# A change to a kernel

A Trainium2 kernel in raw Bass. Each change is traced through the code before it is run; then its result is given, and at the end why.

## The inputs

The reference program's inputs, by name, type and shape:

~~~text
x: float32 [3125, 48]
src: int32 [100000]
dst: int32 [100000]
edge_attr_40: float32 [100000, 40]
edge_type_8: int32 [100000]
edge_weight: float32 [100000]
edge_weight1: float32 [100000, 1]
node_type_119: int32 [3125]
node_vec: float32 [3125]
L0_gnn_Wq: float32 [4, 48, 48]
L0_gnn_gq: float32 [4, 48]
L0_gnn_bq: float32 [4, 48]
L0_gnn_Wk: float32 [4, 48, 48]
L0_gnn_gk: float32 [4, 48]
L0_gnn_bk: float32 [4, 48]
L0_gnn_Wm: float32 [4, 48, 48]
L0_gnn_Wu: float32 [4, 96, 48]
L0_gnn_go: float32 [4, 48]
L0_gnn_bo: float32 [4, 48]
L0_gnn_F1W: float32 [40, 48]
L0_gnn_F1b: float32 [48]
L0_gnn_F2W: float32 [48, 48]
L0_gnn_F2b: float32 [48]
L0_gnn_gn: float32 [48]
L0_gnn_bn: float32 [48]
L0_gnn_emb: float32 [119, 32]
L0_gnn_adapt: float32 [32, 32]
L3_gnn_weight1: float32 [8, 48, 48]
L3_gnn_weight2: float32 [8, 48, 48]
L3_gnn_bias1: float32 [48]
L3_gnn_bias2: float32 [48]
~~~

## The kernel

This version passes the check below. Parts that the changes do not touch are left out, as marked.

~~~python
import math
from contextlib import ExitStack
import numpy as np
import concourse.bass as bass
import concourse.mybir as mybir
F32 = mybir.dt.float32
BF16 = mybir.dt.bfloat16
F16 = mybir.dt.float16
I32 = mybir.dt.int32
ALU = mybir.AluOpType
ACT = mybir.ActivationFunctionType
X = mybir.AxisListType.X
P = 128
N = 3125
E = 100000
H = 48
# ... lines 17 to 20 left out
NB = -(-N // P)
TAIL = N - (NB - 1) * P
EP = 125
ET = E // EP
PAIRS = NB * NB
# ... lines 26 to 36 stand in the diff
SW = H + 1
SPB = 10
class Chain:
    def __init__(self, engine, sem, base=0):
        self.engine, self.sem, self.base, self.n = engine, sem, base, 0
    def note(self, instruction):
        self.n += 1
        instruction.then_inc(self.sem, 1)
    def step(self, instruction):
        self.note(instruction)
        self.engine.wait_ge(self.sem, self.base + self.n)
def sort_edges(nc, mem, io):
    KT = 20
    RT = 8
# ... lines 51 to 53 left out
    FR = 12
    with ExitStack() as ctx:
        def sb(name, shape, dt):
            return ctx.enter_context(nc.sbuf_tensor(name, shape, dt))
        def ps(name, shape, dt=F32):
            return ctx.enter_context(nc.psum_tensor(name, shape, dt))
        def sem(name):
            return ctx.enter_context(nc.semaphore(name))
        sblk = sb("sblk", [EP, ET], F32)
        dblk = sb("dblk", [EP, ET], F32)
        key = sb("key", [EP, ET], F16)
# ... lines 65 to 69 left out
        def sb(name, shape, dt):
            return inner.enter_context(nc.sbuf_tensor(name, shape, dt))
# ... lines 72 to 80 left out
        turn = sb("turn", [EP, ET], F32)
        fill = sb("fill", [P, FR, RW], F32)
# ... lines 83 to 91 left out
        before = sb("before", [NB, 1], F32)
        base = sb("base", [NB, NB], F32)
        earlier = sb("earlier", [NB, NB], F32)
# ... lines 95 to 97 left out
        s_in = sem("s_in")
        s_fill = sem("s_fill")
        s_filled = sem("s_filled")
        s_const = sem("s_const")
        s_dve = sem("s_dve")
# ... lines 103 to 111 left out
        def inner_ps(name, shape, dt=F32):
# ... lines 113 to 116 left out
        TS = [(0, 512), (512, 512), (1024, T - 1024)]
        with nc.Block() as block:
            @block.sync
            def _(sp):
                for tile, name in ((src_i, "src"), (dst_i, "dst"), (typ_i, "edge_type_8")):
# ... lines 122 to 128 stand in the diff
                sp.wait_ge(s_filled, 16 * (T // FR))
            @block.gpsimd
            def _(pool):
                nc.gpsimd.memset(fill[:], 0.0).then_inc(s_fill, 1)
# ... lines 133 to 138 stand in the diff
                nc.gpsimd.iota(iota_t[:], [[1, T]], base=0, channel_multiplier=0,
                               allow_small_or_imprecise_dtypes=True).then_inc(s_const, 1)
                nc.gpsimd.memset(zero_n[:], 0.0).then_inc(s_const, 1)
            @block.scalar
            def _(act):
                act.wait_ge(s_turn, 1)
                nc.scalar.activation(sine, turn[:], ACT.Sin, scale=SIN_SCALE).then_inc(s_sine, 1)
# ... lines 146 to 152 left out
            def _(pe):
                def count(i, first=False):
# ... lines 155 to 166 left out
                nc.tensor.matmul(psc[0][:, 0:1], mem["upper"][0:NB, 0:NB], rows[:],
                                 start=True, stop=True).then_inc(s_before, 1)
# ... lines 169 to 260 left out
                    ch.step(v.tensor_copy(mem["sblk_t"][:, a:a + w], sb_ps[:, c, 0:w]))
        inner.close()
        def sb(name, shape, dt):
            return ctx.enter_context(nc.sbuf_tensor(name, shape, dt))
        rec = sb("rec", [EP, 2, RT, RW], F32)
# ... lines 266 to 293 left out
        with nc.Block() as block:
# ... lines 295 to 321 left out
            def _(act):
                with act.Fori(0, RSTEPS // 2) as i:
                    for b in range(2):
                        act.wait_ge(s_turned, 2 * i + b + 1)
                        nc.scalar.copy(ohbT[:, b, :, 0:EP], turned[b][:, :, 0:EP]).then_inc(s_evac, 1)
# ... lines 327 to 346 left out
            def _(dve):
                v = nc.vector
                dve.wait_ge(s_zero, 1)
                def places(i, first=False):
                    STEPS = 20
                    for b in range(2):
# ... lines 353 to 355 left out
                        iota = iota25[:].unsqueeze(1).to_broadcast([EP, RT, NB])
# ... lines 357 to 383 left out
                        dve.sem_inc(s_place, 1)
# ... lines 385 to 388 left out
def constants(nc, mem):
    with nc.sbuf_tensor("diff", [P, P], F32) as diff, nc.semaphore("s_diff") as s_diff, \
            nc.semaphore("s_made") as s_made, nc.Block() as block:
        @block.gpsimd
        def _(pool):
            nc.gpsimd.iota(diff[:], [[1, P]], base=0, channel_multiplier=-1,
                           allow_small_or_imprecise_dtypes=True).then_inc(s_diff, 1)
            for name in ("iota",):
                nc.gpsimd.iota(mem[name][:], [[1, P]], base=0, channel_multiplier=0,
                               allow_small_or_imprecise_dtypes=True).then_inc(s_diff, 1)
        @block.vector
        def _(dve):
            dve.wait_ge(s_diff, 2)
            for name in ("ident_bf", "ident_hf", "ident"):
# ... lines 403 to 411 stand in the diff
            return ctx.enter_context(nc.sbuf_tensor(name, shape, dt))
        is_last = sb("is_last", [1, T])
        spare = sb("spare", [1, T])
        real = sb("real", [1, T])
        entry = sb("entry", [1, T])
        dblk = sb("dblk_t", [1, T])
# ... lines 418 to 423 stand in the diff
        where = mem["where"]
        def by_group(row):
            return row[:].rearrange("o (g j) -> o g j", j=G)
        with nc.Block() as block:
            @block.gpsimd
            def _(pool):
                nc.gpsimd.iota(spare[:], [[0, T // SPARE], [1, SPARE]], base=PAIRS, channel_multiplier=0,
                               allow_small_or_imprecise_dtypes=True).then_inc(s_iota, 1)
            @block.vector
            def _(dve):
                v = nc.vector
                ch = Chain(dve, s_tab)
                ch.note(v.memset(where[:], 0))
                ch.note(v.memset(mem["keep"][:, 0:1], 0.0))
# ... lines 438 to 443 stand in the diff
                dve.wait_ge(s_iota, 1)
                ch.step(v.tensor_tensor(entry[:], pair, spare[:], ALU.subtract))
                ch.step(v.tensor_tensor(entry[:], entry[:], real[:], ALU.mult))
                ch.step(v.tensor_tensor(entry[:], entry[:], spare[:], ALU.add))
                ch.step(v.tensor_copy(mem["entry"][:], entry[:]))
                ch.step(v.scalar_tensor_tensor(dblk[:], mem["sblk_t"][0:1, :], -float(NB), pair, ALU.mult, ALU.add))
# ... lines 450 to 462 left out
def load_records(nc, mem, engine, rec, s_rec, s_free, i, first):
    for b in range(2):
        if not first:
            engine.wait_ge(s_free, 2 * i + b - 1)
        engine.dma_start(rec[:, b], mem["REC_G"][bass.ds(2 * i + b, 1)].rearrange("g p w -> p (g w)")
                         ).then_inc(s_rec[b], 16)
def adjacency(nc, mem):
    with ExitStack() as ctx:
        def sb(name, shape, dt=F32):
            return ctx.enter_context(nc.sbuf_tensor(name, shape, dt))
        def ps(name, shape, dt=F32):
            return ctx.enter_context(nc.psum_tensor(name, shape, dt))
        def sem(name):
            return ctx.enter_context(nc.semaphore(name))
        rec = sb("a_rec", [P, 2, G * RW])
# ... lines 478 to 482 left out
        sums = [ps(f"a_sums{b}", [P, G, 2 * P]) for b in range(2)]
# ... lines 484 to 494 left out
        with nc.Block() as block:
            @block.gpsimd
            def _(pool):
                load_records(nc, mem, pool, rec, s_rec, s_hot, 0, True)
                with pool.Fori(1, HALF) as i:
                    load_records(nc, mem, pool, rec, s_rec, s_hot, i, False)
# ... lines 501 to 553 left out
            def _(dve):
# ... lines 555 to 572 left out
                def add_up(i, b, first=False):
# ... lines 574 to 576 left out
                    for j in range(G):
                        t = i * (2 * G) + b * G + j
                        slot = b * G + j
# ... lines 580 to 591 left out
def scratch(nc):
    def dram(name, shape, dt=F32):
        return nc.dram_tensor(name, shape, dt, kind="Internal").ap()
    mem = {}
    mem["REC"] = dram("REC", [T * P, RW])
    mem["REC_G"] = mem["REC"].rearrange("(g p r) w -> g p (r w)", p=P, r=G)
    mem["OHT"] = dram("OHT", [NG, P, G * 2 * P], BF16)
    mem["H2"] = dram("H2", [NB * P, RELS * H])
# ... lines 600 to 606 stand in the diff
class Room:
    def __init__(self, nc, ctx, prefix):
        self.nc, self.ctx, self.prefix, self.sems = nc, ctx, prefix, []
        ctx.callback(self.clear)
    def sb(self, name, shape, dt=F32):
        return self.ctx.enter_context(self.nc.sbuf_tensor(self.prefix + name, shape, dt))
    def ps(self, name, shape, dt=F32):
        return self.ctx.enter_context(self.nc.psum_tensor(self.prefix + name, shape, dt))
    def sem(self, name):
        self.sems.append(self.nc.alloc_semaphore(self.prefix + name))
        return self.sems[-1]
# ... lines 618 to 640 stand in the diff
    return ap.unsqueeze(2).to_broadcast([P, NB, w])
def per_feature(ap):
    return ap.unsqueeze(1).to_broadcast([P, NB, H])
# ... lines 644 to 652 left out
        self.count = 0
def norm(nc, dve, ch, sc, out, x, g=None, b=None):
    wide = g is None
    down = 2.0 ** -32 if wide else 1.0
    most = float(np.finfo(np.float32).max) * down * down
# ... lines 658 to 667 left out
    v.tensor_scalar(sc.var[:], sc.var[:], 1.0 / H, 1e-5 * down * down, ALU.mult, ALU.add).then_inc(sc.s_var, 1)
# ... lines 669 to 677 left out
def norm_root(nc, act, sc, n):
    act.wait_ge(sc.s_var, n)
    nc.scalar.activation(sc.root[:], sc.var[:], ACT.Sqrt).then_inc(sc.s_root, 1)
def in_thirds(v, ch, table, row, at, width, x, rest):
    w = x.shape[-1]
    parts = [table[:].rearrange("p (c r) -> p c r", r=row)[:, :, k * width + at:k * width + at + w] for k in range(3)]
    ch.step(v.tensor_copy(parts[0], x))
    ch.step(v.tensor_tensor(rest, x, parts[0], ALU.subtract))
    ch.step(v.tensor_copy(parts[1], rest))
    ch.step(v.tensor_tensor(parts[2], rest, parts[1], ALU.subtract))
# ... lines 688 to 694 left out
def copy_turned(nc, act, xT, w, banks, s_turned, s_copied):
    for q in range(-(-NB // 4)):
        n = min(4, NB - 4 * q) * P
        act.wait_ge(s_turned, q + 1)
        nc.scalar.copy(xT[0:w, 4 * q * P:4 * q * P + n], banks[q % 2][0:w, 0:n]).then_inc(s_copied, 1)
QUADS = -(-NB // 4)
def start_nodes(nc, mem, io):
    for name, shape, dt in (("h", [P, NB, H], F32), ("x", [P, NB, H], F32), ("mult", [P, NB], F32),
# ... lines 703 to 710 stand in the diff
        z = room.sb("z", [P, NB], I32)
        ei = room.sb("ei", [P, NB, GD])
        eiT = room.sb("eiT", [GD, NB * P])
        gd = room.sb("gd", [P, NB, 81])
        rest = room.sb("rest", [P, NB, 81])
# ... lines 716 to 718 left out
        s_turned, s_copied, s_ej, s_dve, s_clip, s_log = (
            room.sem(n) for n in ("s_turned", "s_copied", "s_ej", "s_dve", "s_clip", "s_log"))
# ... lines 721 to 759 left out
            def _(act):
                act.wait_ge(s_clip, 1)
                nc.scalar.activation(mem["logm"][:], clipped[:], ACT.Ln).then_inc(s_log, 1)
                copy_turned(nc, act, eiT, GD, banks, s_turned, s_copied)
# ... lines 764 to 780 left out
                v.tensor_scalar(clipped[:], mem["mult"][:], 1.0, None, ALU.max).then_inc(s_clip, 1)
                dve.wait_ge(s_x, 32)
                ch.note(v.tensor_tensor(gd[:, :, 0:H], mem["x"][:], per_node(mem["mult"][:], H), ALU.mult))
                ch.note(v.tensor_copy(gd[:, :, 80], mem["mult"][:]))
# ... lines 785 to 793 left out
    most = {0: (NB - 1) * DW, G: (NB - 1) * SW3}.get(first, 3 * 512 - SW)
    _, values = nc.values_load_multi_w_load_instructions(
        mem["where"][0:1, bass.ds(n, 1), first:first + count].rearrange("o g k -> o (g k)"),
        engines=[nc.tensor.engine], min_val=0, max_val=most,
        skip_runtime_bounds_check_because="tile_tables works them out from blocks below NB")
    return values
def gather(nc, mem, out, hot, table, at, width, w):
    for k in range(3):
        last = nc.tensor.matmul(out, hot, mem[table][:, k * width:][:, bass.ds(at, w)], start=(k == 0), stop=(k == 2))
    return last
def zero_sums(nc, mem, sums, last_sem):
    for c in range(3):
        last = nc.tensor.matmul(sums[:, c, 0:SPB * SW], mem["nothing"][:], mem["zeros"][:], start=True, stop=False,
                                skip_group_check=True)
    return last
def add_sums(nc, sums, at, hot, msg):
    flat = sums[:].rearrange("p c w -> p (c w)")
    return nc.tensor.matmul(flat[:, bass.ds(at, SW)], hot, msg, start=False, stop=False, skip_group_check=True)
def read_sums(nc, v, ch, mem, sums):
    for c in range(3):
        n = min(SPB, NB - c * SPB)
        ch.step(v.tensor_copy(mem["sums"][:, c * SPB:c * SPB + n], sums[:, c, 0:n * SW].rearrange(
            "p (c w) -> p c w", w=SW)))
# ... lines 817 to 828 left out
        room = Room(nc, ctx, "g_")
        rec = room.sb("rec", [P, 2, G * RW])
        hot = room.sb("hot", [P, 2, G * 2 * P], BF16)
        eaT = room.sb("eaT", [RBF, 2, G * P])
        act_t = room.sb("act_t", [H + 1, 2, G * P])
        oh = room.sb("oh", [P, 2, G, P])
        msg = room.sb("msg", [P, 2, G, SW])
# ... lines 836 to 843 left out
        s_in = [room.sem(f"s_in{b}") for b in range(2)]
        s_eat, s_eac, s_z, s_silu, s_gate, s_got, s_msg, s_agg, s_dve, s_tick, s_one = (
            room.sem(n) for n in ("s_eat", "s_eac", "s_z", "s_silu", "s_gate", "s_got", "s_msg", "s_agg", "s_dve",
                                  "s_tick", "s_one"))
        eat = room.ps("eat", [RBF, G * P])
        zp = room.ps("zp", [H, G * P])
        got = [room.ps(f"got{b}", [P, G, 113]) for b in range(2)]
        gate = room.ps("gate", [P, G, H])
        sums = room.ps("sums", [P, 3, 512])
        def r3(b):
            return rec[:, b].rearrange("p (j w) -> p j w", w=RW)
# ... lines 855 to 858 left out
            def _(sp):
                sp.dma_start(f1w[:], io["L0_gnn_F1W"]).then_inc(s_w, 16)
                sp.dma_start(f1b[:], io["L0_gnn_F1b"].rearrange("(p o) -> p o", o=1)).then_inc(s_w, 16)
                sp.dma_start(f2w[0:H], io["L0_gnn_F2W"]).then_inc(s_w, 16)
                sp.dma_start(f2w[H:H + 1], io["L0_gnn_F2b"].rearrange("(o f) -> o f", o=1)).then_inc(s_w, 16)
                in_turns(sp, [(load_groups(nc, sp, mem, rec, hot, s_in, s_msg, s_got), 0)])
# ... lines 865 to 911 left out
                def add(n, b, first):
                    pe.wait_ge(s_msg, n + 1)
                    at = places(nc, pe, mem, n, G + 1, 1)
                    for j in range(G):
                        last = add_sums(nc, sums, at[0], oh[:, b, j], msg[:, b, j])
                    last.then_inc(s_agg, 1)
# ... lines 918 to 930 left out
                    ch.note(v.tensor_tensor(oh[:, b], mem["iota"][:].unsqueeze(1).to_broadcast([P, G, P]),
                                            r3(b)[:, :, SL:SL + 1].to_broadcast([P, G, P]), ALU.is_equal))
# ... lines 933 to 948 left out
def after_gate(nc, mem):
    with ExitStack() as ctx:
        room = Room(nc, ctx, "ag_")
        total = room.sb("total", [P, NB])
        s_dve = room.sem("s_dve")
        sc = NormScratch(room)
        with nc.Block() as block:
            @block.scalar
            def _(act):
                norm_root(nc, act, sc, 1)
# ... lines 959 to 962 left out
                ch.step(v.tensor_scalar(total[:], mem["sums"][:, :, H], 1e-8, None, ALU.max))
# ... lines 964 to 967 left out
def attention_tables(nc, mem, io, layer):
    with ExitStack() as ctx:
        room = Room(nc, ctx, f"t{layer}_")
        hT = room.sb("hT", [H, NB * P])
        w = room.sb("w", [H, 2 * H])
        rows = room.sb("rows", [P, 4, H])
# ... lines 974 to 979 stand in the diff
        qk = room.ps("qk", [P, 5, 512])
        with nc.Block() as block:
            @block.sync
            def _(sp):
                sp.dma_start(w[:, 0:H], io["L0_gnn_Wq"][layer]).then_inc(s_w, 16)
                sp.dma_start(w[:, H:2 * H], io["L0_gnn_Wk"][layer]).then_inc(s_w, 16)
                for k, name in enumerate(("gq", "bq", "gk", "bk")):
                    sp.dma_start(rows[:, k], io["L0_gnn_" + name][layer].partition_broadcast(P)).then_inc(s_w, 16)
            @block.scalar
            def _(act):
                copy_turned(nc, act, hT, H, banks, s_turned, s_copied)
                norm_root(nc, act, sc, 1)
                norm_root(nc, act, sc, 2)
# ... lines 993 to 1002 left out
            def _(dve):
# ... lines 1004 to 1006 left out
                ch.step(v.tensor_copy(kk[:, :, H], mem["logm"][:]))
                dve.wait_ge(s_qk, 1)
                dve.wait_ge(s_w, 96)
                for c in range(5):
# ... lines 1011 to 1194 stand in the diff
        hT = room.sb("hT", [H, NB * P])
        mT = room.sb("mT", [H, NB * P])
        aT = room.sb("aT", [H, NB * P])
# ... lines 1198 to 1202 left out
        s_w, s_dve, s_turned, s_copied, s_turned2, s_copied2, s_mean, s_m, s_mc, s_z = (
            room.sem(n) for n in ("s_w", "s_dve", "s_turned", "s_copied", "s_turned2", "s_copied2", "s_mean", "s_m",
                                  "s_mc", "s_z"))
        sc = NormScratch(room)
# ... lines 1207 to 1209 left out
        with nc.Block() as block:
            @block.sync
            def _(sp):
                sp.dma_start(wm[:], io["L0_gnn_Wm"][layer]).then_inc(s_w, 16)
                sp.dma_start(wu[:], io["L0_gnn_Wu"][layer].rearrange("(k p) n -> p k n", p=H)).then_inc(s_w, 16)
# ... lines 1215 to 1247 left out
                ch.step(v.tensor_scalar(den[:], mem["sums"][:, :, H], 1e-10, None, ALU.add))
                ch.step(v.reciprocal(den[:], den[:]))
                v.tensor_tensor(mean[:], mem["sums"][:, :, 0:H], per_node(den[:], H), ALU.mult).then_inc(s_mean, 1)
# ... lines 1251 to 1261 left out
        room = Room(nc, ctx, f"r{k}_")
        s_dve = room.sem("s_dve")
        sc = NormScratch(room)
        with nc.Block() as block:
            @block.scalar
            def _(act):
                norm_root(nc, act, sc, 1)
            @block.vector
            def _(dve):
                ch = Chain(dve, s_dve)
                ch.step(nc.vector.tensor_tensor(mem["x"][:], mem["x"][:], add, ALU.add))
                norm(nc, dve, ch, sc, out, mem["x"][:])
def propagate(nc, mem, half, steps, degrees):
    SLOTS = 5
# ... lines 1276 to 1278 left out
        room = Room(nc, ctx, f"p{half}_")
        block_row = room.sb("row", [P, SLOTS, NB * P])
        f = room.sb("f", [P, NB, H])
        first = room.sb("first", [P, NB, H])
        got = room.sb("got", [P, NB, H])
# ... lines 1284 to 1287 left out
        s_used, s_f, s_acc, s_dve, s_deg, s_root, s_start = (
            room.sem(n) for n in ("s_used", "s_f", "s_acc", "s_dve", "s_deg", "s_root", "s_start"))
# ... lines 1290 to 1307 left out
                        nc.tensor.matmul(acc[:, c, 0:SPB * SW], mem["nothing"][:], mem["zeros"][:], start=True,
                                         stop=False, skip_group_check=True)
# ... lines 1310 to 1321 left out
            def _(act):
                if degrees:
                    act.wait_ge(s_deg, 1)
                    nc.scalar.activation(root[:], deg[:], ACT.Sqrt).then_inc(s_root, 1)
# ... lines 1326 to 1376 left out
        room = Room(nc, ctx, "q_")
# ... lines 1378 to 1444 left out
        room = Room(nc, ctx, "l_")
        rec = room.sb("rec", [P, 2, G * RW])
        row = room.sb("row", [P, 2, G, H])
        oh = room.sb("oh", [P, 2, G, P])
        msg = room.sb("msg", [P, 2, G, SW])
        s_in = [room.sem(f"s_in{b}") for b in range(2)]
        s_got = [room.sem(f"s_got{b}") for b in range(2)]
        s_msg, s_agg, s_dve, s_zero, s_tick = (room.sem(n) for n in ("s_msg", "s_agg", "s_dve", "s_zero", "s_tick"))
        sums = room.ps("sums", [P, 3, 512])
        table = mem["H2"].rearrange("n (r w) -> (n r) w", w=H)
        def r3(b):
            return rec[:, b].rearrange("p (j w) -> p j w", w=RW)
# ... lines 1457 to 1460 left out
            def _(sp):
                in_turns(sp, [(load_groups(nc, sp, mem, rec, None, s_in, s_msg, None), 0)])
# ... lines 1463 to 1478 left out
                def add(n, b, first):
                    pe.wait_ge(s_msg, n + 1)
                    at = places(nc, pe, mem, n, 2 * G, G)
                    for j in range(G):
                        last = add_sums(nc, sums, at[j], oh[:, b, j], msg[:, b, j])
                    last.then_inc(s_agg, 1)
# ... lines 1485 to 1496 left out
                    ch.note(v.tensor_tensor(oh[:, b], mem["iota"][:].unsqueeze(1).to_broadcast([P, G, P]),
                                            r3(b)[:, :, DL:DL + 1].to_broadcast([P, G, P]), ALU.is_equal))
# ... lines 1499 to 1506 left out
def finish(nc, mem, io, out):
    with ExitStack() as ctx:
        room = Room(nc, ctx, "f_")
        b2 = room.sb("b2", [P, H])
        result = room.sb("result", [P, NB, H])
        s_w, s_dve, s_done, s_out = (room.sem(n) for n in ("s_w", "s_dve", "s_done", "s_out"))
        sc = NormScratch(room)
        body = (NB - 1) * P
        with nc.Block() as block:
            @block.sync
            def _(sp):
                sp.dma_start(b2[:], io["L3_gnn_bias2"].partition_broadcast(P)).then_inc(s_w, 16)
                sp.wait_ge(s_done, 1)
                sp.dma_start(out[0:body].rearrange("(c p) f -> p c f", p=P), result[:, 0:NB - 1]).then_inc(s_out, 16)
                sp.dma_start(out[body:N], result[0:TAIL, NB - 1]).then_inc(s_out, 16)
                sp.wait_ge(s_out, 32)
            @block.scalar
            def _(act):
                norm_root(nc, act, sc, 1)
            @block.vector
            def _(dve):
# ... lines 1528 to 1533 left out
                dve.sem_inc(s_done, 1)
def gnn_stack(nc, io, out):
    mem = scratch(nc)
# ... lines 1537 to 1540 left out
    start_nodes(nc, mem, io)
    gate_pass(nc, mem, io)
# ... lines 1543 to 1551 stand in the diff
    residual_norm(nc, mem, mem["x"][:], mem["h"][:], 1)
    propagate(nc, mem, 1, 10, 0)
# ... lines 1554 to 1574 left out
~~~

## The check

Each version is built for the chip and then run in the instruction-level simulator with its race detector on. The run must end, and the outputs must be finite and agree with the reference within bounds. A version can fail by a data race, a semaphore race, a deadlock, NaN or inf, wrong values, a read of memory that it has not written, or a refusal by the build. The simulator fills memory that was never written with NaN and refuses most reads of bytes that still belong to an earlier tile.

## Change 1, to the kernel above

~~~diff
--- before.py
+++ after.py
@@ -26,11 +26,12 @@
 G = 4
 T = -(-(E // P + PAIRS + (G - 1) * NB) // (2 * G)) * (2 * G)
 NG = T // G
+PAD = 49
 CW, W1, W2, W3, NORM, SL, DL, GIDX = 50, 51, 52, 53, 54, 55, 56, 57
 RW = 58
 META = RW - CW
-BIG = 1e30
-DW = 243
+BIG = 2.0 ** 100
+DW = 294
 SW3 = 147
 SPARE = 2 * G
 WHERE = 12
@@ -122,7 +123,7 @@
                     sp.dma_start(tile[:], io[name].rearrange("(p t) -> p t", p=EP)).then_inc(s_in, 16)
                 sp.dma_start(wt[:], io["edge_weight"].rearrange("(p t) -> p t", p=EP)).then_inc(s_in, 16)
                 sp.dma_start(nrm[:], io["edge_weight1"].rearrange("(p t) o -> p (t o)", p=EP)).then_inc(s_in, 16)
-                sp.wait_ge(s_fill, 3)
+                sp.wait_ge(s_fill, 4)
                 whole = mem["REC"].rearrange("(p k r) w -> p k r w", p=P, r=FR)
                 for k in range(T // FR):
                     sp.dma_start(whole[:, k], fill[:]).then_inc(s_filled, 16)
@@ -133,6 +134,7 @@
                 pool.wait_ge(s_fill, 1)
                 nc.gpsimd.memset(fill[:, :, SL:SL + 1], -1.0).then_inc(s_fill, 1)
                 nc.gpsimd.memset(fill[:, :, DL:DL + 1], -1.0).then_inc(s_fill, 1)
+                nc.gpsimd.memset(fill[:, :, PAD:PAD + 1], -BIG).then_inc(s_fill, 1)
                 nc.gpsimd.iota(iota25[:], [[1, NB]], base=0, channel_multiplier=0,
                                allow_small_or_imprecise_dtypes=True).then_inc(s_const, 1)
                 nc.gpsimd.memset(ones_n[:], 1.0).then_inc(s_const, 1)
@@ -403,9 +405,11 @@
                 nc.vector.tensor_scalar(mem[name][:], diff[:], 0.0, None, ALU.is_equal).then_inc(s_made, 1)
             nc.vector.tensor_scalar(mem["upper"][:], diff[:], 0.0, None, ALU.is_gt).then_inc(s_made, 1)
             nc.vector.tensor_scalar(mem["lower"][:], diff[:], 0.0, None, ALU.is_lt).then_inc(s_made, 1)
-            dve.wait_ge(s_made, 5)
+            nc.vector.tensor_scalar(mem["apart"][:], diff[:], 0.0, -BIG, ALU.not_equal, ALU.mult).then_inc(s_made, 1)
+            dve.wait_ge(s_made, 6)
 def tile_tables(nc, mem):
-    for name, shape, dt in (("keep", [P, T], F32), ("entry", [1, T], I32), ("where", [1, NG, WHERE], I32)):
+    for name, shape, dt in (("keep", [P, T], F32), ("entry", [1, T], I32), ("where", [1, NG, WHERE], I32),
+                            ("goes_on", [P, NG], F32), ("fresh", [P, NG], F32), ("last", [1, NB], I32)):
         mem[name] = nc.alloc_sbuf_tensor("m_" + name, shape, dt)
     with ExitStack() as ctx:
         def sb(name, shape, dt=F32):
@@ -418,6 +422,8 @@
         sblk = sb("sblk_c", [1, T])
         sums_at = sb("sums_at", [1, T])
         bank = sb("bank", [1, T])
+        upto = sb("upto", [1, NB, NG])
+        groups = sb("groups", [1, NB])
         s_iota = ctx.enter_context(nc.semaphore("s_iota"))
         s_tab = ctx.enter_context(nc.semaphore("s_tab"))
         pair = mem["pair"][0:1, :]
@@ -438,6 +444,14 @@
                 ch.note(v.tensor_tensor(mem["keep"][:, 1:T], mem["pair"][:, 1:T], mem["pair"][:, 0:T - 1],
                                         ALU.is_equal))
                 ch.note(v.memset(is_last[:], 0.0))
+                sblk_g = mem["sblk_t"][:].rearrange("p (g j) -> p g j", j=G)[:, :, 0]
+                ch.note(v.memset(mem["goes_on"][:, 0:1], 0.0))
+                ch.step(v.tensor_tensor(mem["goes_on"][:, 1:NG], sblk_g[:, 1:NG], sblk_g[:, 0:NG - 1], ALU.is_equal))
+                ch.note(v.tensor_scalar(mem["fresh"][:], mem["goes_on"][:], 0.0, -2 * BIG, ALU.is_equal, ALU.mult))
+                ch.step(v.tensor_tensor(upto[:], sblk_g[0:1].unsqueeze(1).to_broadcast([1, NB, NG]),
+                                        mem["iota"][0:1, 0:NB].unsqueeze(2).to_broadcast([1, NB, NG]), ALU.is_le))
+                ch.step(v.tensor_reduce(groups[:], upto[:], X, ALU.add))
+                ch.step(v.tensor_scalar(mem["last"][:], groups[:], 1.0, None, ALU.subtract))
                 ch.step(v.tensor_scalar(sblk[:], mem["sblk_t"][0:1, :], float(NB - 1), None, ALU.min))
                 ch.step(v.tensor_tensor(is_last[:, 0:T - 1], pair[:, 1:T], pair[:, 0:T - 1], ALU.not_equal))
                 ch.step(v.scalar_tensor_tensor(real[:], pair, float(PAIRS), is_last[:], ALU.is_lt, ALU.mult))
@@ -600,7 +614,7 @@
     mem["ADJ"] = dram("ADJ", [PAIRS + SPARE, P, 2 * P])
     for name, shape, dt in (("pair", [P, T], F32), ("sblk_t", [P, T], F32),
                             ("ident_bf", [P, P], BF16), ("ident_hf", [P, P], F16), ("ident", [P, P], F32),
-                            ("upper", [P, P], F32), ("lower", [P, P], F32),
+                            ("apart", [P, P], BF16), ("upper", [P, P], F32), ("lower", [P, P], F32),
                             ("iota", [P, P], F32)):
         mem[name] = nc.alloc_sbuf_tensor("m_" + name, shape, dt)
     return mem
@@ -618,23 +632,27 @@
     def clear(self):
         self.nc.clear_and_free_semaphores(self.sems)
         self.nc.all_engine_barrier()
-def in_turns(engine, stages):
+def in_turns(engine, stages, slots=2):
     most = max(lag for _, lag in stages)
     def turn(n, slot):
         for stage, lag in stages:
             if isinstance(n, int):
                 if 0 <= n - lag < NG:
-                    stage(n - lag, (n - lag) % 2, n - lag < 2)
+                    stage(n - lag, (n - lag) % slots, n - lag < slots)
             else:
-                stage(n - lag, (slot - lag) % 2, False)
-    start = (most + 3) // 2
-    for n in range(2 * start):
-        turn(n, n % 2)
-    with engine.Fori(start, NG // 2) as i:
-        for b in range(2):
-            turn(2 * i + b, b)
+                stage(n - lag, (slot - lag) % slots, False)
+    start = -(-(most + slots) // slots)
+    for n in range(slots * start):
+        turn(n, n % slots)
+    with engine.Fori(start, NG // slots) as i:
+        for b in range(slots):
+            turn(slots * i + b, b)
     for n in range(NG, NG + most):
-        turn(n, n % 2)
+        turn(n, n % slots)
+def loaded(n, slot, each, slots):
+    return each * (n // slots) + each if isinstance(n, int) else (each // slots) * (n - slot) + each
+def past(n, count):
+    return not isinstance(n, int) or n >= count
 def nodes(ap):
     return ap.rearrange("p c w -> p (c w)")
 def per_node(ap, w):
@@ -703,8 +721,7 @@
                             ("logm", [P, NB], F32), ("sums", [P, NB, SW], F32),
                             ("table_d", [P, NB * DW], BF16), ("table_s", [P, NB * SW3], BF16),
                             ("rows", [P, 2 + 2 * LAYERS, H], F32),
-                            ("nothing", [1, P], F32), ("zeros", [1, SPB * SW], F32),
-                            ("scores", [P, T], F32), ("tops", [P, T], F32)):
+                            ("nothing", [1, P], F32), ("zeros", [1, SPB * SW], F32)):
         mem[name] = nc.alloc_sbuf_tensor("m_" + name, shape, dt)
     with ExitStack() as ctx:
         room = Room(nc, ctx, "i_")
@@ -974,6 +991,7 @@
         q = room.sb("q", [P, NB, SW])
         kk = room.sb("kk", [P, NB, SW])
         rest = room.sb("rest", [P, NB, SW])
+        ones = room.sb("ones", [P, NB])
         s_w, s_dve, s_turned, s_copied, s_qk = (room.sem(n) for n in ("s_w", "s_dve", "s_turned", "s_copied", "s_qk"))
         sc = NormScratch(room)
         banks = [room.ps(f"bank{b}", [P, 512]) for b in range(2)]
@@ -1011,184 +1029,182 @@
                     block_qk = qk[:, c, 0:10 * H].rearrange("p (c w) -> p c w", w=2 * H)
                     ch.note(v.tensor_copy(q[:, 5 * c:5 * c + 5, 0:H], block_qk[:, :, 0:H]))
                     ch.step(v.tensor_copy(kk[:, 5 * c:5 * c + 5, 0:H], block_qk[:, :, H:2 * H]))
+                in_thirds(v, ch, mem["table_d"], DW, SW, 2 * SW, mem["h"][:], rest[:, :, 0:H])
+                ch.step(v.memset(ones[:], 1.0))
+                in_thirds(v, ch, mem["table_d"], DW, SW + H, 2 * SW, ones[:].unsqueeze(2), rest[:, :, 0:1])
                 norm(nc, dve, ch, sc, q[:, :, 0:H], q[:, :, 0:H], rows[:, 0], rows[:, 1])
                 norm(nc, dve, ch, sc, kk[:, :, 0:H], kk[:, :, 0:H], rows[:, 2], rows[:, 3])
-                in_thirds(v, ch, mem["table_d"], DW, 0, 81, kk[:], rest[:])
+                in_thirds(v, ch, mem["table_d"], DW, 0, 2 * SW, kk[:], rest[:])
                 in_thirds(v, ch, mem["table_s"], SW3, 0, SW, q[:], rest[:])
-def score_pass(nc, mem, layer):
+def attention_pass(nc, mem, layer):
+    SLOTS = 4
     with ExitStack() as ctx:
         room = Room(nc, ctx, f"s{layer}_")
-        rec = room.sb("rec", [P, 2, G * RW])
-        hot = room.sb("hot", [P, 2, G * 2 * P], BF16)
+        rec = room.sb("rec", [P, SLOTS, G * RW])
+        hot = room.sb("hot", [P, SLOTS, G, 2, P], BF16)
         key = room.sb("key", [P, G, SW])
         prod = room.sb("prod", [P, G, SW])
-        sc = room.sb("sc", [P, 2, G])
-        other = room.sb("other", [P, 2, G, P], BF16)
-        masked = room.sb("masked", [P, 2, G, P])
-        s_in = [room.sem(f"s_in{b}") for b in range(2)]
-        s_got, s_sc, s_masked, s_mt, s_mx, s_dve = (
-            room.sem(n) for n in ("s_got", "s_sc", "s_masked", "s_mt", "s_mx", "s_dve"))
-        got = [room.ps(f"got{b}", [P, 2, G, SW]) for b in range(2)]
+        raw = room.sb("raw", [P, G])
+        sc = room.sb("sc", [P, SLOTS, G])
+        oh = room.sb("oh", [P, SLOTS, G, P])
+        low = room.sb("low", [P, 1])
+        top3 = room.sb("top3", [P, 2, 3], BF16)
+        ref = room.sb("ref", [P, G])
+        diff = room.sb("diff", [P, 2, G])
+        es = room.sb("es", [P, 2, G])
+        msg = room.sb("msg", [P, 2, G, SW])
+        tops = room.sb("tops", [P, NG])
+        parts = room.sb("parts", [P, SW, NG])
+        best = room.sb("best", [P, NG])
+        scale = room.sb("scale", [P, 2, NG])
+        s_in = [room.sem(f"s_in{b}") for b in range(SLOTS)]
+        s_got, s_sc, s_mt, s_top, s_ref, s_diff, s_es, s_msg, s_agg, s_part, s_dve, s_scale, s_exp = (
+            room.sem(n) for n in ("s_got", "s_sc", "s_mt", "s_top", "s_ref", "s_diff", "s_es", "s_msg",
+                                  "s_agg", "s_part", "s_dve", "s_scale", "s_exp"))
+        gotd = [room.ps(f"gotd{b}", [P, G, 2 * SW]) for b in range(SLOTS)]
+        gotq = room.ps("gotq", [P, 2, G, SW])
         mt = [room.ps(f"mt{b}", [P, G, P]) for b in range(2)]
+        small = room.ps("small", [P, 2, SW + 3 * G])
+        gref = small[:, :, SW:SW + 3 * G].rearrange("p b (g k) -> p b g k", k=3)
         def r3(b):
             return rec[:, b].rearrange("p (j w) -> p j w", w=RW)
         with nc.Block() as block:
             @block.sync
             def _(sp):
-                in_turns(sp, [(load_groups(nc, sp, mem, rec, hot, s_in, s_sc, s_got), 0)])
+                def load(n, b, first):
+                    if not first:
+                        sp.wait_ge(s_sc, n - 3)
+                    sp.dma_start(rec[:, b], mem["REC_G"][bass.ds(n, 1)].rearrange("g p w -> p (g w)")
+                                 ).then_inc(s_in[b], 16)
+                    if not first:
+                        sp.wait_ge(s_ref, n - 3)
+                    sp.dma_start(hot[:, b].rearrange("p g k c -> p (g k c)"),
+                                 mem["OHT"][bass.ds(n, 1)].rearrange("g p w -> p (g w)")).then_inc(s_in[b], 16)
+                in_turns(sp, [(load, 0)], SLOTS)
             @block.tensor
             def _(pe):
                 def gathers(n, b, first):
-                    pe.wait_ge(s_in[b], 32 + 32 * (n // 2) if isinstance(n, int) else 16 * (n - b) + 32)
+                    pe.wait_ge(s_in[b], loaded(n, b, 32, SLOTS))
                     if not first:
+                        pe.wait_ge(s_msg, n - 3)
+                    if past(n, 2):
                         pe.wait_ge(s_sc, n - 1)
                     at = places(nc, pe, mem, n, 0, G) + places(nc, pe, mem, n, G, 1)
                     for j in range(G):
-                        gather(nc, mem, got[b][:, 0, j], hot[:, b, 2 * j * P:(2 * j + 1) * P], "table_d", at[j], 81, SW)
-                        last = gather(nc, mem, got[b][:, 1, j], hot[:, b, (2 * j + 1) * P:(2 * j + 2) * P],
-                                      "table_s", at[G], SW, SW)
+                        gather(nc, mem, gotd[b][:, j], hot[:, b, j, 0], "table_d", at[j], 2 * SW, 2 * SW)
+                        last = gather(nc, mem, gotq[:, b % 2, j], hot[:, b, j, 1], "table_s", at[G], SW, SW)
                     last.then_inc(s_got, 1)
-                def turn_masked(n, b, first):
-                    pe.wait_ge(s_masked, n + 1)
-                    if not first:
-                        pe.wait_ge(s_mx, n - 1)
+                def turn_scores(n, b, first):
+                    pe.wait_ge(s_sc, n + 1)
+                    if past(n, 2):
+                        pe.wait_ge(s_top, n - 1)
+                    nc.tensor.matmul(mt[b % 2][:], mem["apart"][:], hot[:, b, :, 1], start=True, stop=False)
                     for j in range(G):
-                        last = nc.tensor.transpose(mt[b][:, j], masked[:, b, j], mem["ident"][:])
+                        last = nc.tensor.matmul(mt[b % 2][:, j], sc[:, b, j:j + 1].to_broadcast([P, P]),
+                                                mem["ident"][:], start=False, stop=(j == G - 1),
+                                                skip_group_check=True)
                     last.then_inc(s_mt, 1)
-                in_turns(pe, [(gathers, 0), (turn_masked, 1)])
-            @block.scalar
-            def _(act):
-                def mask(n, b, first):
-                    act.wait_ge(s_sc, n + 1)
-                    if not first:
-                        act.wait_ge(s_mt, n - 1)
+                def gather_tops(n, b, first):
+                    pe.wait_ge(s_top, n + 1)
+                    if past(n, 2):
+                        pe.wait_ge(s_diff, n - 1)
                     for j in range(G):
-                        last = nc.scalar.activation(masked[:, b, j], other[:, b, j], ACT.Identity, scale=-BIG,
-                                                    bias=sc[:, b, j:j + 1])
-                    last.then_inc(s_masked, 1)
-                in_turns(act, [(mask, 0)])
-            @block.vector
-            def _(dve):
-                v = nc.vector
-                def score(n, b, first):
-                    STEPS = 5
-                    ch = Chain(dve, s_dve, n * STEPS)
-                    dve.wait_ge(s_in[b], 32 + 32 * (n // 2) if isinstance(n, int) else 16 * (n - b) + 32)
-                    if not first:
-                        dve.wait_ge(s_masked, n - 1)
-                    ch.note(v.tensor_tensor(other[:, b], mem["iota"][:].unsqueeze(1).to_broadcast([P, G, P]),
-                                            r3(b)[:, :, SL:SL + 1].to_broadcast([P, G, P]), ALU.not_equal))
-                    dve.wait_ge(s_got, n + 1)
-                    ch.step(v.scalar_tensor_tensor(key[:], r3(b)[:, :, 0:SW], 0.1, got[b][:, 0], ALU.mult, ALU.add))
-                    ch.step(v.tensor_tensor(prod[:], key[:], got[b][:, 1], ALU.mult))
-                    ch.step(v.tensor_reduce(sc[:, b], prod[:], X, ALU.add))
-                    ch.step(v.tensor_copy(mem["scores"][:, bass.ds(n * G, G)], sc[:, b]))
-                    dve.sem_inc(s_sc, 1)
-                    assert ch.n == STEPS
-                def greatest(n, b, first):
-                    dve.wait_ge(s_mt, n + 1)
-                    v.tensor_reduce(mem["tops"][:, bass.ds(n * G, G)], mt[b][:], X, ALU.max).then_inc(s_mx, 1)
-                in_turns(dve, [(score, 0), (greatest, 1)])
-                dve.wait_ge(s_mx, NG)
-def softmax_tables(nc, mem, layer):
-    with ExitStack() as ctx:
-        room = Room(nc, ctx, f"m{layer}_")
-        other = room.sb("other", [P, 2, T])
-        junk = room.sb("junk", [P, T])
-        top = room.sb("top", [P, NB])
-        rest = room.sb("rest", [P, NB, H])
-        ones = room.sb("ones", [P, NB])
-        s_dve = room.sem("s_dve")
-        with nc.Block() as block:
-            @block.vector
-            def _(dve):
-                v = nc.vector
-                ch = Chain(dve, s_dve)
-                for c in range(NB):
-                    ch.step(v.tensor_scalar(other[:, c % 2], mem["sblk_t"][:], float(c), -BIG, ALU.not_equal, ALU.mult))
-                    ch.step(v.tensor_tensor_reduce(junk[:], mem["tops"][:], other[:, c % 2], 1.0, -BIG,
-                                                   ALU.add, ALU.max, top[:, c:c + 1]))
-                ch.step(v.tensor_scalar(top[:], top[:], -BIG, None, ALU.max))
-                in_thirds(v, ch, mem["table_s"], SW3, 0, SW, top[:].unsqueeze(2), rest[:, :, 0:1])
-                in_thirds(v, ch, mem["table_d"], DW, 0, 81, mem["h"][:], rest[:])
-                ch.step(v.memset(ones[:], 1.0))
-                in_thirds(v, ch, mem["table_d"], DW, H, 81, ones[:].unsqueeze(2), rest[:, :, 0:1])
-def weight_pass(nc, mem, layer):
-    with ExitStack() as ctx:
-        room = Room(nc, ctx, f"w{layer}_")
-        rec = room.sb("rec", [P, 2, G * RW])
-        hot = room.sb("hot", [P, 2, G * 2 * P], BF16)
-        oh = room.sb("oh", [P, 2, G, P])
-        diff = room.sb("diff", [P, 2, G])
-        es = room.sb("es", [P, 2, G])
-        msg = room.sb("msg", [P, 2, G, SW])
-        s_in = [room.sem(f"s_in{b}") for b in range(2)]
-        s_got, s_diff, s_es, s_msg, s_agg, s_dve = (
-            room.sem(n) for n in ("s_got", "s_diff", "s_es", "s_msg", "s_agg", "s_dve"))
-        got = [room.ps(f"got{b}", [P, G, SW + 1]) for b in range(2)]
-        sums = room.ps("sums", [P, 3, 512])
-        def r3(b):
-            return rec[:, b].rearrange("p (j w) -> p j w", w=RW)
-        with nc.Block() as block:
-            @block.sync
-            def _(sp):
-                in_turns(sp, [(load_groups(nc, sp, mem, rec, hot, s_in, s_diff, s_got), 0)])
-            @block.tensor
-            def _(pe):
-                def gathers(n, b, first):
-                    pe.wait_ge(s_in[b], 32 + 32 * (n // 2) if isinstance(n, int) else 16 * (n - b) + 32)
-                    if not first:
-                        pe.wait_ge(s_msg, n - 1)
-                    at = places(nc, pe, mem, n, 0, G) + places(nc, pe, mem, n, G, 1)
-                    for j in range(G):
-                        gather(nc, mem, got[b][:, j, 0:SW], hot[:, b, 2 * j * P:(2 * j + 1) * P], "table_d",
-                               at[j], 81, SW)
-                        last = gather(nc, mem, got[b][:, j, SW:SW + 1], hot[:, b, (2 * j + 1) * P:(2 * j + 2) * P],
-                                      "table_s", at[G], SW, 1)
-                    last.then_inc(s_got, 1)
+                        last = nc.tensor.matmul(gref[:, b % 2, j], hot[:, b, j, 1], top3[:, b % 2],
+                                                start=True, stop=True)
+                    last.then_inc(s_ref, 1)
                 def add(n, b, first):
                     pe.wait_ge(s_msg, n + 1)
-                    at = places(nc, pe, mem, n, G + 1, 1)
+                    if past(n, 2):
+                        pe.wait_ge(s_part, n - 1)
                     for j in range(G):
-                        last = add_sums(nc, sums, at[0], oh[:, b, j], msg[:, b, j])
+                        last = nc.tensor.matmul(small[:, b % 2, 0:SW], oh[:, b, j], msg[:, b % 2, j],
+                                                start=(j == 0), stop=(j == G - 1))
                     last.then_inc(s_agg, 1)
-                zero_sums(nc, mem, sums, None)
-                in_turns(pe, [(gathers, 0), (add, 2)])
+                in_turns(pe, [(gathers, 0), (turn_scores, 1), (gather_tops, 2), (add, 3)], SLOTS)
             @block.scalar
             def _(act):
                 def exponent(n, b, first):
                     act.wait_ge(s_diff, n + 1)
-                    if not first:
+                    if past(n, 2):
                         act.wait_ge(s_msg, n - 1)
-                    nc.scalar.activation(es[:, b], diff[:, b], ACT.Exp).then_inc(s_es, 1)
-                in_turns(act, [(exponent, 0)])
+                    nc.scalar.activation(es[:, b % 2], diff[:, b % 2], ACT.Exp).then_inc(s_es, 1)
+                def keep_sums(n, b, first):
+                    act.wait_ge(s_agg, n + 1)
+                    nc.scalar.copy(parts[:, :, bass.ds(n, 1)].rearrange("p w o -> p (w o)"),
+                                   small[:, b % 2, 0:SW]).then_inc(s_part, 1)
+                in_turns(act, [(exponent, 2), (keep_sums, 4)], SLOTS)
             @block.vector
             def _(dve):
                 v = nc.vector
-                def differences(n, b, first):
-                    STEPS = 3
+                STEPS = 12
+                def score(n, b, first):
                     ch = Chain(dve, s_dve, n * STEPS)
-                    dve.wait_ge(s_in[b], 32 + 32 * (n // 2) if isinstance(n, int) else 16 * (n - b) + 32)
+                    dve.wait_ge(s_in[b], loaded(n, b, 32, SLOTS))
                     if not first:
-                        dve.wait_ge(s_agg, n - 1)
+                        dve.wait_ge(s_agg, n - 3)
                     ch.note(v.tensor_tensor(oh[:, b], mem["iota"][:].unsqueeze(1).to_broadcast([P, G, P]),
                                             r3(b)[:, :, SL:SL + 1].to_broadcast([P, G, P]), ALU.is_equal))
                     dve.wait_ge(s_got, n + 1)
-                    if not first:
-                        dve.wait_ge(s_es, n - 1)
-                    ch.step(v.tensor_tensor(diff[:, b], mem["scores"][:, bass.ds(n * G, G)], got[b][:, :, SW],
-                                            ALU.subtract))
-                    ch.step(v.tensor_scalar(diff[:, b], diff[:, b], 20.0, None, ALU.min))
-                    dve.sem_inc(s_diff, 1)
-                    assert ch.n == STEPS
+                    ch.step(v.scalar_tensor_tensor(key[:], r3(b)[:, :, 0:SW], 0.1, gotd[b][:, :, 0:SW],
+                                                   ALU.mult, ALU.add))
+                    ch.step(v.tensor_tensor(prod[:], key[:], gotq[:, b % 2], ALU.mult))
+                    ch.step(v.tensor_reduce(raw[:], prod[:], X, ALU.add))
+                    v.tensor_tensor(sc[:, b], raw[:], r3(b)[:, :, PAD], ALU.add).then_inc(s_sc, 1)
+                    assert ch.n == 4
+                def top(n, b, first):
+                    ch = Chain(dve, s_dve, (n + 1) * STEPS + 4)
+                    dve.wait_ge(s_mt, n + 1)
+                    ch.step(v.tensor_reduce(tops[:, bass.ds(n, 1)], mt[b % 2][:].rearrange("p j e -> p (j e)"),
+                                            X, ALU.max))
+                    ch.step(v.tensor_copy(top3[:, b % 2, 0:1], tops[:, bass.ds(n, 1)]))
+                    ch.step(v.tensor_tensor(low[:], tops[:, bass.ds(n, 1)], top3[:, b % 2, 0:1], ALU.subtract))
+                    ch.step(v.tensor_copy(top3[:, b % 2, 1:2], low[:]))
+                    v.tensor_tensor(top3[:, b % 2, 2:3], low[:], top3[:, b % 2, 1:2], ALU.subtract
+                                    ).then_inc(s_top, 1)
+                    assert ch.n == 4
+                def differences(n, b, first):
+                    ch = Chain(dve, s_dve, (n + 2) * STEPS + 8)
+                    dve.wait_ge(s_ref, n + 1)
+                    ch.step(v.tensor_reduce(ref[:], gref[:, b % 2], X, ALU.add))
+                    ch.step(v.tensor_tensor(diff[:, b % 2], sc[:, b], ref[:], ALU.subtract))
+                    v.tensor_scalar(diff[:, b % 2], diff[:, b % 2], 20.0, None, ALU.min).then_inc(s_diff, 1)
+                    assert ch.n == 2
                 def messages(n, b, first):
                     dve.wait_ge(s_es, n + 1)
-                    v.tensor_tensor(msg[:, b], got[b][:, :, 0:SW], es[:, b].unsqueeze(2).to_broadcast([P, G, SW]),
-                                    ALU.mult).then_inc(s_msg, 1)
-                in_turns(dve, [(differences, 0), (messages, 1)])
-                dve.wait_ge(s_agg, NG)
-                ch = Chain(dve, s_dve, NG * 3)
-                read_sums(nc, v, ch, mem, sums)
+                    if past(n, 2):
+                        dve.wait_ge(s_agg, n - 1)
+                    v.tensor_tensor(msg[:, b % 2], gotd[b][:, :, SW:2 * SW],
+                                    es[:, b % 2].unsqueeze(2).to_broadcast([P, G, SW]), ALU.mult).then_inc(s_msg, 1)
+                in_turns(dve, [(messages, 3), (score, 0), (top, 1), (differences, 2)], SLOTS)
+        with nc.Block() as block:
+            @block.scalar
+            def _(act):
+                act.wait_ge(s_scale, 1)
+                nc.scalar.activation(scale[:], scale[:], ACT.Exp).then_inc(s_exp, 1)
+            @block.vector
+            def _(dve):
+                v = nc.vector
+                dve.sem_clear(s_dve)
+                ch = Chain(dve, s_dve)
+                ch.step(v.tensor_tensor_scan(best[:], mem["fresh"][:], tops[:], 0.0, ALU.add, ALU.max))
+                ch.note(v.memset(scale[:, 0, 0:1], 0.0))
+                ch.note(v.tensor_tensor(scale[:, 0, 1:NG], best[:, 0:NG - 1], best[:, 1:NG], ALU.subtract))
+                ch.step(v.tensor_tensor(scale[:, 1], tops[:], best[:], ALU.subtract))
+                v.tensor_scalar(scale[:], scale[:], 20.0, None, ALU.min).then_inc(s_scale, 1)
+                dve.wait_ge(s_exp, 1)
+                ch.step(v.tensor_tensor(scale[:, 0], scale[:, 0], mem["goes_on"][:], ALU.mult))
+                ch.step(v.tensor_tensor(parts[:], parts[:], scale[:, 1].unsqueeze(1).to_broadcast([P, SW, NG]),
+                                        ALU.mult))
+                add_groups(nc, dve, ch, mem, parts, scale[:, 0])
+def add_groups(nc, dve, ch, mem, parts, carry):
+    v = nc.vector
+    for w in range(SW):
+        ch.note(v.tensor_tensor_scan(parts[:, w], carry, parts[:, w], 0.0, ALU.mult, ALU.add))
+    dve.wait_ge(ch.sem, ch.base + ch.n)
+    for c in range(NB):
+        at = nc.vector.value_load(mem["last"][0:1, c:c + 1], min_val=0, max_val=NG - 1)
+        ch.note(v.tensor_copy(mem["sums"][:, c], parts[:, :, bass.ds(at, 1)].rearrange("p w o -> p (w o)")))
+    dve.wait_ge(ch.sem, ch.base + ch.n)
 def update(nc, mem, io, layer):
     with ExitStack() as ctx:
         room = Room(nc, ctx, f"u{layer}_")
@@ -1543,9 +1559,7 @@
     after_gate(nc, mem)
     for layer in range(LAYERS):
         attention_tables(nc, mem, io, layer)
-        score_pass(nc, mem, layer)
-        softmax_tables(nc, mem, layer)
-        weight_pass(nc, mem, layer)
+        attention_pass(nc, mem, layer)
         update(nc, mem, io, layer)
     residual_norm(nc, mem, mem["x"][:], mem["h"][:], 0)
     propagate(nc, mem, 0, 5, 1)
~~~

### Trace

1. Hunks in order.
   - Constants: `PAD = 49`, `BIG = 2.0 ** 100`, `DW = 294`.
   - sort_edges: a fourth `s_fill` increment, and column 49 of `fill` set to -BIG.
   - constants: bf16 `apart`, and `s_made` now reaches 6.
   - tile_tables: `goes_on`, `fresh`, `last`, `upto`, `groups`, with extra steps on `s_tab`.
   - scratch: allocates `apart`.
   - in_turns: takes `slots`; helpers `loaded` and `past` are new.
   - start_nodes: `scores` and `tops` leave.
   - attention_tables: 98-wide thirds in `table_d`.
   - Three passes become `attention_pass`, with four SBUF slots, PSUM tensors `gotd` x4, `gotq`, `mt` x2, `small`, thirteen further semaphores, a second Block, and `add_groups`.
   - gnn_stack: calls the new pass.

2. Constants and fill. `s_fill` gets 1 from the whole memset, then SL, DL and PAD, which makes 4; `sp.wait_ge(s_fill, 4)` matches. The pool waits for 1 before the column writes, and the three columns are disjoint. Column 49 lies above 0:SW (0 to 48) and below CW = 50. The lines that fill column 49 of real records are left out.

3. constants. Three idents, `upper`, `lower` and `apart` give six increments, and the wait is 6. `apart` holds 0 on the diagonal and -2^100 elsewhere, which bf16 represents exactly.

4. tile_tables. T = 1488 and NG = 372. `goes_on[:, 0:1]` is noted and `goes_on[:, 1:NG]` is stepped, so the cumulative wait covers both before `fresh` reads them. `upto` is stepped, then `groups`, then `last`. `upto` takes 25*372*4 = 37200 bytes. Every read is behind a step.

5. in_turns. For slots=2, `-(-(most + 2) // 2)` equals `(most + 3) // 2`, so old callers keep their trips. For slots=4: most 0 gives start 1; most 3 gives ceil(7/4) = 2; most 4 gives 2. The loop ends at 372/4 = 93 exactly. `loaded` at n = 4 gives 64; with symbolic n it gives 8*(n - slot) + 32, which at n = 8, slot 0 is 96, and the integer form agrees.

6. Tables. DW = 3*98. The largest start is 24*294 = 7056; the third part begins at 196, and 196 + 7056 + 98 = 7350 is the end of the table. Columns 0:49 come from `kk`, 49:97 from `h`, 97 from `ones`, so all 98 are written.

7. Space. `parts` takes 49*372*4 = 72912 bytes and the rest of the room about 29 KB. The visible persistent tensors come to about 89 KB. The sum is near 191 KB against about 208 KiB, with hidden tensors unknown. PSUM at one bank each is 4 + 1 + 2 + 1 = 8 banks.

8. Loads. `rec` of slot b is reloaded after `s_sc >= n - 3`, so score(n-4) is finished, and its wait on `s_got` shows that the tensor engine passed its own `s_in` wait. `hot` waits `s_ref >= n - 3`, after gather_tops(n-4), the last reader. Both hold.

9. Does PE write a PSUM bank that another engine reads? `gotq` is one tensor of 1568 bytes holding both slots. In turn 1, gathers(1) waits only for `s_in[1] >= 32`, since `past(1, 2)` is false and `first` is true. It writes `gotq[:, 1]` while score(0) may read `gotq[:, 0]` for `prod`. The PSUM page of the Trainium skill says two engines on one bank and quadrant collide even on disjoint columns. Bytes are disjoint, but nothing orders the bank accesses. The same question applies to `small`, which DVE reads through `gref`, ACT reads through `0:SW`, and PE writes. This is a possible fault that depends on timing and on whether the detector works by bank.

10. Score arithmetic. `mt` gets -2^100 times the one-hots of other nodes, plus `sc` of each edge. A padding edge has a zero one-hot and sc = -2^100. The result is finite: -2^100 for a node without edges. `ref` sums three bf16 parts, a padding difference is -2^100, and its exponent is 0. The values close.

11. The vector chain. Do the bases match the count of `s_dve`? `STEPS = 12`. Stage by stage:
    - score: one note and three steps, `assert ch.n == 4`; the `sc` instruction increments `s_sc` only.
    - top: four steps; its fifth instruction increments `s_top`.
    - differences: two steps, `assert ch.n == 2`; its third instruction increments `s_diff`.
    - messages: increments `s_msg` only.
   A full turn therefore adds 4 + 4 + 2 = 10, while the bases advance by 12.

12. By hand from zero. Turn 0 on DVE runs score(0) alone, since `0 <= n - lag` drops the other stages. Base 0: `oh` makes s_dve 1, `key` 2 with wait 2, `prod` 3 with wait 3, the reduce 4 with wait 4. `s_sc` becomes 1.
    Turn 1: messages(-2) is dropped. score(1) has base `n * STEPS` = 12. `oh` makes s_dve 5. After `s_got >= 2`, `key` makes it 6, and `ch.step` issues `wait_ge(s_dve, 12 + 2)` = 14.

13. Can anything else raise `s_dve` from 6 to 14? The only users are `Chain(dve, s_dve, ...)` in the DVE stream itself, which stands at that wait. No `sem_inc(s_dve, ...)` appears in the new pass, and `dve.sem_clear(s_dve)` comes in the later Block. `Chain.step` is printed in full and waits on `self.base + self.n`. The wait is never met. Even a stage constant of 10 would leave turn 1 at base 10 against a value of 4, because the skipped stages add nothing.

14. What follows the stop: PE passes turn_scores(0), which waits `s_sc >= 1`, then in turn 2 gathers(2) needs `s_sc >= 1` and runs, while turn_scores(1) waits `s_sc >= 2` for ever. ACT waits on `s_diff`, and SP, after groups 0 to 3, waits on `s_sc >= 1` and then `s_ref >= 1`. All engines stand.

15. Second Block and `add_groups`. The scan restarts through -2*BIG, `scale[:, 0, 0:1]` is set, and the carry is multiplied by `goes_on`. These read as sound, but they are never reached.

16. Weighing. The unmet wait on `s_dve` holds on every schedule, in the second turn of the first layer's pass. The shared `gotq` bank could be reported slightly earlier, in the overlap of gathers(1) with score(0), but only if timing and the detector make it so. The forecast is a hang, with the bank conflict as the second candidate.

Verdict before the run: it deadlocks (chance of passing: 3 in 100).

### Result

The version failed with a data race.

~~~text
PsumBankConflict: PSUM bank conflict (core 0): PE WRITE(s0_gotq) and the earlier DVE READ(s0_gotq) both use PSUM bank 4, partitions 0-31, and nothing orders them: the earlier instruction is DVE instruction #8709 and engine PE is only synchronized with DVE instructions through #8706.
Prior Instruction I-5529 : DVE TensorTensor wait:S[s0_s_dve]>=2 out=[dt.float32@s0_prod_set:[[196, 128], [1, 196]]] in=[dt.float32@s0_key_set:[[196, 128], [1, 196]], dt.float32@s0_gotq_set:[[392, 128], [1, 196]]] op=AluOpType.mult  update:S[s0_s_dve]++1
Current Instruction I-3859 :  PE Matmult out=[dt.float32@s0_gotq_set+196:[[392, 128], [1, 49]]] in=[dt.bfloat16@m_table_s_set:R[PE_tmp_3857][[3675, 128], [1, 49]], dt.bfloat16@s0_hot_set+1152:[[4096, 128], [1, 128]]] start_tensor_calc=True stop_tensor_calc=False tile_size=(128, 128) tile_position=(0, 0) 
~~~

## Trying a fix

Step 9: PE I-3859 is gathers(1), writing `gotq` at offset 196; DVE I-5529 is score(0)'s `prod`, #8709, beyond the synchronized #8706. Bank 4 needs `s_sc >= n`; `small` needs DVE, ACT and PE in turn. Steps 11 to 13's `s_dve` counts need one semaphore per stage.

~~~diff
--- before.py
+++ after.py
@@ -1059,4 +1059,5 @@
         scale = room.sb("scale", [P, 2, NG])
         s_in = [room.sem(f"s_in{b}") for b in range(SLOTS)]
+        s_split, s_sub = (room.sem(n) for n in ("s_split", "s_sub"))
         s_got, s_sc, s_mt, s_top, s_ref, s_diff, s_es, s_msg, s_agg, s_part, s_dve, s_scale, s_exp = (
             room.sem(n) for n in ("s_got", "s_sc", "s_mt", "s_top", "s_ref", "s_diff", "s_es", "s_msg",
@@ -1088,6 +1089,6 @@
                     if not first:
                         pe.wait_ge(s_msg, n - 3)
-                    if past(n, 2):
-                        pe.wait_ge(s_sc, n - 1)
+                    if past(n, 1):
+                        pe.wait_ge(s_sc, n)
                     at = places(nc, pe, mem, n, 0, G) + places(nc, pe, mem, n, G, 1)
                     for j in range(G):
@@ -1107,6 +1108,6 @@
                 def gather_tops(n, b, first):
                     pe.wait_ge(s_top, n + 1)
-                    if past(n, 2):
-                        pe.wait_ge(s_diff, n - 1)
+                    if past(n, 1):
+                        pe.wait_ge(s_part, n)
                     for j in range(G):
                         last = nc.tensor.matmul(gref[:, b % 2, j], hot[:, b, j, 1], top3[:, b % 2],
@@ -1121,5 +1122,5 @@
                                                 start=(j == 0), stop=(j == G - 1))
                     last.then_inc(s_agg, 1)
-                in_turns(pe, [(gathers, 0), (turn_scores, 1), (gather_tops, 2), (add, 3)], SLOTS)
+                in_turns(pe, [(gathers, 0), (turn_scores, 1), (add, 3), (gather_tops, 2)], SLOTS)
             @block.scalar
             def _(act):
@@ -1133,11 +1134,10 @@
                     nc.scalar.copy(parts[:, :, bass.ds(n, 1)].rearrange("p w o -> p (w o)"),
                                    small[:, b % 2, 0:SW]).then_inc(s_part, 1)
-                in_turns(act, [(exponent, 2), (keep_sums, 4)], SLOTS)
+                in_turns(act, [(keep_sums, 3), (exponent, 2)], SLOTS)
             @block.vector
             def _(dve):
                 v = nc.vector
-                STEPS = 12
                 def score(n, b, first):
-                    ch = Chain(dve, s_dve, n * STEPS)
+                    ch = Chain(dve, s_dve, n * 4)
                     dve.wait_ge(s_in[b], loaded(n, b, 32, SLOTS))
                     if not first:
@@ -1153,5 +1153,5 @@
                     assert ch.n == 4
                 def top(n, b, first):
-                    ch = Chain(dve, s_dve, (n + 1) * STEPS + 4)
+                    ch = Chain(dve, s_split, n * 4)
                     dve.wait_ge(s_mt, n + 1)
                     ch.step(v.tensor_reduce(tops[:, bass.ds(n, 1)], mt[b % 2][:].rearrange("p j e -> p (j e)"),
@@ -1164,5 +1164,5 @@
                     assert ch.n == 4
                 def differences(n, b, first):
-                    ch = Chain(dve, s_dve, (n + 2) * STEPS + 8)
+                    ch = Chain(dve, s_sub, n * 2)
                     dve.wait_ge(s_ref, n + 1)
                     ch.step(v.tensor_reduce(ref[:], gref[:, b % 2], X, ALU.add))
@@ -1177,4 +1177,5 @@
                                     es[:, b % 2].unsqueeze(2).to_broadcast([P, G, SW]), ALU.mult).then_inc(s_msg, 1)
                 in_turns(dve, [(messages, 3), (score, 0), (top, 1), (differences, 2)], SLOTS)
+                dve.wait_ge(s_part, NG)
         with nc.Block() as block:
             @block.scalar
~~~

Each `gotq` write now follows the previous score. In `small`, `s_msg` puts add after differences, and `s_part` puts gather_tops after keep_sums, so all three engines alternate. With add and keep_sums placed first, every wait points to an earlier stage. Separate counts of 4, 4 and 2 match the stages even at start-up. Two more semaphores, column 49 of real records and the untried second Block remain the risks; a pass is likelier than not. Chance of passing: 77 in 100.

The patched version stopped with an error in the simulator.

~~~text
RuntimeError: Attempt to read from psum tensor s0_mt0 but that data is in the middle of an accumulation group. 
~~~

### A second try, on top of the first

The first fault is gone: the run got past `gotq` and reached a read of `s0_mt0`, so one that it hid now shows. turn_scores opens one group over all 512 columns of `mt[b % 2]` with `start=True, stop=False`, then adds `sc` in four slices of 128. The reduce in top, the only reader of `mt`, takes all 512. A repair can close every column that was opened. `gather` shows the form that already runs: each slice opens and closes its own group before the next starts, so clearing the bank's written-bits harms no open sum. Each slice then also needs no `skip_group_check`, which goes.

~~~diff
--- before.py
+++ after.py
@@ -1100,9 +1100,8 @@
                     if past(n, 2):
                         pe.wait_ge(s_top, n - 1)
-                    nc.tensor.matmul(mt[b % 2][:], mem["apart"][:], hot[:, b, :, 1], start=True, stop=False)
                     for j in range(G):
+                        nc.tensor.matmul(mt[b % 2][:, j], mem["apart"][:], hot[:, b, j, 1], start=True, stop=False)
                         last = nc.tensor.matmul(mt[b % 2][:, j], sc[:, b, j:j + 1].to_broadcast([P, P]),
-                                                mem["ident"][:], start=False, stop=(j == G - 1),
-                                                skip_group_check=True)
+                                                mem["ident"][:], start=False, stop=True)
                     last.then_inc(s_mt, 1)
                 def gather_tops(n, b, first):
~~~

Every slice is now a complete two-matmul group over the same 128 columns, so the reduce finds nothing open and the sums are unchanged. The clearing at each start comes after the previous slice has closed. Waits and counts stay as they were. The later stages, the scans and `add_groups` have still not been seen to run, and column 49 of real records rests on left-out lines, so some risk of a further fault remains. Chance of passing: 77 in 100.

The patched version passed the check.

The run confirms that the patched version is ordered and complete in the simulator; it was not run on a chip. The first try orders the bank accesses and mends the `s_dve` counts, and it gives up the overlap of gathers(n) with score(n-1). The second try only meets the simulator's rule on open groups. The orders on `small` and the closing `s_part` wait were not tested alone. The `s_part` wait left in add is now redundant.

"With add and keep_sums placed first": add stands third, before gather_tops. "every wait points to an earlier stage": gather_tops(n) waits for keep_sums(n-1), a later stage of an earlier group.

## Why change 1 failed

The message and the Trainium skill's PSUM page order different engines by bank and quadrant, whatever the address. Before the change `got{b}` gave each slot its own bank. The page reports `PSUM_COLLISION` and wrong read data when such accesses overlap; whether these do was not run.

The simulator also refuses a read of columns whose group, opened without `skip_group_check`, is still open. On a chip, the page says, `last_mm` has no observable effect, and a synchronised read of a partial sum is allowed. The reduce in top already waited for `s_mt`, which the last matmul of turn_scores raises, so by the page the form before the second try would give the same sums on a chip.

The trace in hindsight. Step 9 found the exact pair but called it "a possible fault that depends on timing", and step 16 ranked it below the hang, assuming without a check that the hang could come first.

Step 12 held the answer. score(1) reaches its dead wait only after `s_got >= 2`, and gathers(1) supplies that increment after writing `gotq[:, 1]`. The unordered pair is thus issued before the stall on every schedule, and the message judges by what "orders them", not by overlap in time.

Steps 11 to 13 still hold by the printed arithmetic: `s_dve` is 6 and the wait is 14. That hang was never run, since the race stopped the first run and the first try already gave each stage its own count. The exposure of `small` that step 9 raised follows from the same rule, but no run tested it alone.

Step 10 worked out the values in `mt` without asking whether each column's group had been closed before the read. The run after the first try stopped there.

To carry over. When a change puts two slots of a PSUM tensor in one bank, check that any two accesses by different engines to one quadrant of that bank are ordered, whichever slot each touches. By the page this includes two reads. Before ranking a hang above such a pair, check whether the hanging wait can be reached without issuing that pair. Where one matmul without `skip_group_check` opens a group over several slices, check that each slice is closed before it is read, since the simulator refuses the read otherwise.
